# A change to a kernel

A Trainium2 kernel in Tile. Each change is traced through the code before it is run; then its result is given, and at the end why.

## The inputs

The reference program's inputs, by name, type and shape:

~~~text
x: float32 [64, 256, 256]
ctx_1024: float32 [64, 120, 256]
g_xattn: float32 [2]
g_ffn: float32 [2]
L0_xattn_Wq: float32 [1024, 256]
L0_xattn_Wk: float32 [1024, 256]
L0_xattn_Wv: float32 [1024, 256]
L0_xattn_Wo: float32 [256, 1024]
L0_xattn_bo: float32 [256]
L0_ffn_gate_w: float32 [256, 8]
L0_ffn_gate_b: float32 [8]
L0_ffn_expert_w: float32 [8, 256, 256]
L0_ffn_expert_b: float32 [8, 256]
L1_xattn_wq: float32 [256, 256]
L1_xattn_bq: float32 [256]
L1_xattn_wk: float32 [256, 256]
L1_xattn_bk: float32 [256]
L1_xattn_wv: float32 [256, 256]
L1_xattn_bv: float32 [256]
L1_xattn_wo: float32 [256, 256]
L1_xattn_bo: float32 [256]
L1_ffn_router_indices: int32 [512, 2]
L1_ffn_routing_weights: float32 [512, 8]
L1_ffn_gate_up_proj: float32 [8, 256, 512]
L1_ffn_gate_up_proj_bias: float32 [8, 512]
L1_ffn_down_proj: float32 [8, 256, 256]
L1_ffn_down_proj_bias: float32 [8, 256]
~~~

## The kernel

This version passes the check below.

~~~python
from contextlib import ExitStack
import concourse.bass as bass
import concourse.tile as tile
from concourse import mybir
from concourse.masks import make_identity
from concourse._compat import with_exitstack
F32 = mybir.dt.float32
I32 = mybir.dt.int32
AF = mybir.ActivationFunctionType
ALU = mybir.AluOpType
AX = mybir.AxisListType
P = 128
D = 256
NQ = 256
NK = 120
NB = 2
NT = NB * NQ // P
TOK = NB * NQ
CTX = NB * NK
H0, D0 = 16, 64
H1, D1 = 16, 16
NC0 = H0 * D0 // P
NE = 8
VW = 2 * D1
EPS = 1e-5
THRESHOLD = 0.1
ALPHA = 1.702
LIMIT = 7.0
@with_exitstack
def kernel_body(
    ctx: ExitStack,
    tc: tile.TileContext,
    x,
    ctxT,
    g,
    wqT0,
    wkT0,
    wvT0,
    woT0,
    bo0,
    gate_w,
    gate_b,
    expert_w,
    expert_b,
    wq1,
    bq1,
    wk1,
    bk1,
    wv1,
    bv1,
    wo1,
    bo1,
    ridx,
    rw,
    gu_w,
    gu_b,
    dn_w,
    dn_b,
    out,
    n_groups,
):
    nc = tc.nc
    PSUM = bass.MemoryType.PSUM
    const = ctx.enter_context(tc.tile_pool(name="const", bufs=1))
    wp = ctx.enter_context(tc.tile_pool(name="weights", bufs=1))
    xp = ctx.enter_context(tc.tile_pool(name="x", bufs=3))
    cp = ctx.enter_context(tc.tile_pool(name="ctx", bufs=3))
    lnp = ctx.enter_context(tc.tile_pool(name="ln", bufs=2))
    xnp = ctx.enter_context(tc.tile_pool(name="xn", bufs=1))
    t4 = ctx.enter_context(tc.tile_pool(name="t4", bufs=4))
    qp = ctx.enter_context(tc.tile_pool(name="q", bufs=2))
    kp = ctx.enter_context(tc.tile_pool(name="k", bufs=2))
    vp = ctx.enter_context(tc.tile_pool(name="v", bufs=2))
    exp_f = ctx.enter_context(tc.tile_pool(name="exp_f", bufs=4))
    exp_b = ctx.enter_context(tc.tile_pool(name="exp_b", bufs=4))
    atp = ctx.enter_context(tc.tile_pool(name="attnT", bufs=6))
    aop = ctx.enter_context(tc.tile_pool(name="ao", bufs=1))
    bdp = ctx.enter_context(tc.tile_pool(name="bd", bufs=2))
    sm = ctx.enter_context(tc.tile_pool(name="small", bufs=4))
    ps_s = ctx.enter_context(tc.tile_pool(name="ps_s", bufs=2, space=PSUM))
    ps_m = ctx.enter_context(tc.tile_pool(name="ps_m", bufs=4, space=PSUM))
    def mm_psum():
        return ps_m.tile([P, 512], F32, tag="mm", name="mm")
    def t_psum():
        return ps_m.tile([P, 512], F32, tag="mm", name="tp")
    xv = x.rearrange("(b p c) d -> p b (c d)", p=P, c=NQ // P)
    ov = out.rearrange("(b p c) d -> p b (c d)", p=P, c=NQ // P)
    ctxv = ctxT.rearrange("(k p) n -> p k n", p=P)
    def load_group(gi):
        xt = xp.tile([P, NT, D], F32, tag="x", name="xt")
        nc.sync.dma_start(
            out=xt.rearrange("p (b c) d -> p b (c d)", b=NB),
            in_=xv[:, gi * NB : (gi + 1) * NB, :],
        )
        ct = cp.tile([P, 2, CTX], F32, tag="ct", name="ct")
        nc.sync.dma_start(out=ct, in_=ctxv[:, :, gi * CTX : (gi + 1) * CTX])
        return xt, ct
    first = load_group(0)
    def weight(ap, name, k):
        n = ap.shape[-1]
        t = wp.tile([P, k, n], F32, tag=name, name=name)
        nc.sync.dma_start(out=t, in_=ap.rearrange("(k p) n -> p k n", p=P))
        return t
    def rows(ap, name):
        n = ap.shape[-1]
        t = const.tile([P, n], F32, tag=name, name=name)
        nc.sync.dma_start(out=t, in_=ap.partition_broadcast(P))
        return t
    def plain(ap, name, dtype=F32):
        t = const.tile(list(ap.shape), dtype, tag=name, name=name)
        nc.sync.dma_start(out=t, in_=ap)
        return t
    ident = const.tile([P, P], F32, tag="ident", name="ident")
    make_identity(nc, ident)
    mhalf = const.tile([P, NT], F32, tag="mhalf", name="mhalf")
    nc.gpsimd.memset(mhalf, -0.5)
    wk0_s = weight(wkT0, "wk0", 2)
    wv0_s = weight(wvT0, "wv0", 2)
    wq0_s = weight(wqT0, "wq0", 2)
    g_s = rows(g, "g")
    bo0_s = rows(bo0, "bo0")
    wo0_s = weight(woT0, "wo0", NC0)
    gw_s = weight(gate_w, "gw", 2)
    gb_s = rows(gate_b, "gb")
    ew_s = wp.tile([P, 2, NE, D], F32, tag="ew", name="ew")
    for k in range(2):
        nc.sync.dma_start(
            out=ew_s[:, k], in_=expert_w[:, k * P : (k + 1) * P, :].rearrange("e p n -> p e n")
        )
    def padded(ap, name):
        t = const.tile([P, ap.shape[-1]], F32, tag=name, name=name)
        nc.gpsimd.memset(t, 0.0)
        nc.sync.dma_start(out=t[: ap.shape[0], :], in_=ap)
        return t
    eb_s = padded(expert_b, "eb")
    wT = const.tile([P, TOK], F32, tag="wT", name="wT")
    nc.gpsimd.memset(wT, 0.0)
    wq1_s = weight(wq1, "wq1", 2)
    wk1_s = weight(wk1, "wk1", 2)
    wv1_s = weight(wv1, "wv1", 2)
    wo1_s = weight(wo1, "wo1", 2)
    bq1_s = plain(bq1, "bq1")
    bk1_s = plain(bk1, "bk1")
    bv1_s = rows(bv1, "bv1")
    bo1_s = rows(bo1, "bo1")
    tg = const.tile([P, 4], F32, tag="tg", name="tg")
    nc.scalar.activation(tg, g_s, AF.Tanh)
    tg_x0, tg_x1, tg_f0, tg_f1 = (tg[:, i : i + 1] for i in range(4))
    nc.vector.tensor_scalar(bo0_s, bo0_s, tg_x0, None, ALU.mult)
    nc.vector.tensor_scalar(bo1_s, bo1_s, tg_x1, None, ALU.mult)
    hmask8 = const.tile([P, 8], F32, tag="hmask8", name="hmask8")
    nc.gpsimd.memset(hmask8, 1.0)
    nc.gpsimd.affine_select(
        out=hmask8, in_=hmask8, compare_op=ALU.is_ge, fill=0.0,
        base=0, pattern=[[-D1, 8]], channel_multiplier=1,
    )
    nc.gpsimd.affine_select(
        out=hmask8, in_=hmask8, compare_op=ALU.is_ge, fill=0.0,
        base=D1 - 1, pattern=[[D1, 8]], channel_multiplier=-1,
    )
    hmask = const.tile([P, 4], F32, tag="hmask", name="hmask")
    nc.gpsimd.tensor_tensor(hmask, hmask8[:, :4], hmask8[:, 4:], ALU.add)
    vsp = []
    for i in range(2):
        t = const.tile([NK, NB, H1 // 2, 2 * VW], F32, tag=f"vsp{i}", name=f"vsp{i}")
        nc.gpsimd.memset(t, 0.0)
        vsp.append(t)
    def layernorm_T(xt):
        st = lnp.tile([P, NT, 6], F32, tag="st", name="st")
        mv = lnp.tile([P, NT, 2], F32, tag="mv", name="mv")
        for t in range(NT):
            nc.vector.bn_stats(out=st[:, t, :], in_=xt[:, t, :])
            nc.vector.bn_aggr(out=mv[:, t, :], in_=st[:, t, :])
        rstd = lnp.tile([P, NT], F32, tag="rstd", name="rstd")
        nc.gpsimd.tensor_scalar(rstd, mv[:, :, 1], EPS, None, ALU.add)
        nc.gpsimd.tensor_tensor(rstd, rstd, mhalf, ALU.pow)
        yield 0.5
        xn = xnp.tile([P, NT, D], F32, tag="xn", name="xn")
        for t in range(NT):
            nc.vector.tensor_scalar(
                xn[:, t, :], xt[:, t, :], mv[:, t, 0:1], rstd[:, t : t + 1],
                ALU.subtract, ALU.mult,
            )
        yield 0.5
        xnT = t4.tile([P, 2, TOK], F32, tag="t4", name="xnT")
        for k in range(2):
            tp = t_psum()
            for t in range(NT):
                nc.tensor.transpose(
                    tp[:, t * P : (t + 1) * P], xn[:, t, k * P : (k + 1) * P], ident
                )
            nc.scalar.copy(xnT[:, k, :], tp)
            yield 0.5
        return xnT
    def softmax(sp, scale, pool):
        sv = sp[:, :, : 4 * NK].rearrange("p j (c n) -> p j c n", n=NK)
        mx = sm.tile([P, 2, 4], F32, tag="mx", name="mx")
        nc.vector.tensor_reduce(mx, sv, AX.X, ALU.max)
        ex = pool.tile([P, 2, 4, NK], F32, tag="ex", name="ex")
        nc.vector.tensor_tensor(
            ex, sv, mx.unsqueeze(3).to_broadcast([P, 2, 4, NK]), ALU.subtract
        )
        nc.scalar.activation(ex, ex, AF.Exp, scale=scale)
        s = sm.tile([P, 2, 4], F32, tag="sum", name="sum")
        nc.vector.tensor_reduce(s, ex, AX.X, ALU.add)
        nc.vector.reciprocal(s, s)
        nc.gpsimd.tensor_tensor(
            ex, ex, s.unsqueeze(3).to_broadcast([P, 2, 4, NK]), ALU.mult
        )
        return ex
    def transposed(exs, c):
        tp = t_psum()
        for j in range(2):
            for t in range(2):
                o = (j * 2 + t) * P
                nc.tensor.transpose(tp[:NK, o : o + P], exs[t][:, j, c, :], ident)
        aT = atp.tile([NK, 2, NQ], F32, tag="aT", name="aT")
        nc.scalar.copy(aT.rearrange("p j n -> p (j n)"), tp[:NK, :])
        return aT
    def project_out(xt, ts, aoT, w, n, gate):
        ps = mm_psum()
        for i in range(2):
            for c in range(n):
                nc.tensor.matmul(
                    ps[:, i * D : (i + 1) * D],
                    lhsT=aoT[:, c, i * P : (i + 1) * P],
                    rhs=w[:, c, :],
                    start=(c == 0),
                    stop=(c == n - 1),
                )
            if n > 2 and i == 0:
                yield 0.43 * n
        xs = xt[:, ts : ts + 2, :].rearrange("p t d -> p (t d)")
        nc.vector.scalar_tensor_tensor(xs, ps, gate, xs, ALU.mult, ALU.add)
        yield 0.43 * n
    def add_bias(xt, gated_bias):
        nc.gpsimd.tensor_tensor(
            xt, xt, gated_bias.unsqueeze(1).to_broadcast([P, NT, D]), ALU.add
        )
    def context0(ct):
        kT = kp.tile([P, NC0, CTX], F32, tag="kT", name="kT", bufs=1)
        for c2 in range(NC0 // 2):
            ps = mm_psum()
            for i in range(2):
                c = c2 * 2 + i
                for k in range(2):
                    nc.tensor.matmul(
                        ps[:, i * CTX : (i + 1) * CTX],
                        lhsT=wk0_s[:, k, c * P : (c + 1) * P],
                        rhs=ct[:, k, :],
                        start=(k == 0),
                        stop=(k == 1),
                    )
            nc.scalar.copy(
                kT[:, c2 * 2 : c2 * 2 + 2, :].rearrange("p c n -> p (c n)"), ps[:, : 2 * CTX]
            )
            yield 1.6
        vs = []
        for b in range(NB):
            v = vp.tile([NK, H0 * D0], F32, tag="v0", name="v0")
            for n in range(2):
                ps = mm_psum()
                for k in range(2):
                    nc.tensor.matmul(
                        ps[:NK, :],
                        lhsT=ct[:, k, b * NK : (b + 1) * NK],
                        rhs=wv0_s[:, k, n * 512 : (n + 1) * 512],
                        start=(k == 0),
                        stop=(k == 1),
                    )
                nc.scalar.copy(v[:, n * 512 : (n + 1) * 512], ps[:NK, :])
                yield 1.7
            vs.append(v)
        return kT, vs
    def attention0(xt, xnT, kT, vs):
        nch = NC0 // 2
        def queries(b, hf):
            qT = qp.tile([P, nch, NQ], F32, tag="qT", name="qT")
            for c2 in range(nch // 2):
                ps = mm_psum()
                for i in range(2):
                    c = hf * nch + c2 * 2 + i
                    for k in range(2):
                        nc.tensor.matmul(
                            ps[:, i * NQ : (i + 1) * NQ],
                            lhsT=wq0_s[:, k, c * P : (c + 1) * P],
                            rhs=xnT[:, k, b * NQ : (b + 1) * NQ],
                            start=(k == 0),
                            stop=(k == 1),
                        )
                nc.scalar.copy(
                    qT[:, c2 * 2 : c2 * 2 + 2, :].rearrange("p c n -> p (c n)"), ps
                )
                yield 1.7
            return qT
        def scores(b, hf, qT):
            exs = []
            for t in range(2):
                sp = ps_s.tile([P, 2, 512], F32, tag="sp", name="sp")
                for ci in range(nch):
                    for j in range(2):
                        r = slice(j * D0, (j + 1) * D0)
                        nc.tensor.matmul(
                            sp[:, j, ci * NK : (ci + 1) * NK],
                            lhsT=qT[r, ci, t * P : (t + 1) * P],
                            rhs=kT[r, hf * nch + ci, b * NK : (b + 1) * NK],
                            start=True,
                            stop=True,
                        )
                exs.append(softmax(sp, D0**-0.5, exp_f))
                yield 0.9
            return exs
        def attend(b, hf, exs, aoT):
            for c2 in range(nch // 2):
                aTs = []
                for i in range(2):
                    aTs.append(transposed(exs, c2 * 2 + i))
                    yield 0.45
                ps = mm_psum()
                for i in range(2):
                    for j in range(2):
                        h = 2 * (hf * nch + c2 * 2 + i) + j
                        nc.tensor.matmul(
                            ps[j * D0 : (j + 1) * D0, i * NQ : (i + 1) * NQ],
                            lhsT=vs[b][:, h * D0 : (h + 1) * D0],
                            rhs=aTs[i][:, j, :],
                            start=True,
                            stop=True,
                        )
                c = hf * nch + c2 * 2
                nc.scalar.copy(
                    aoT[:, c : c + 2, :], ps.rearrange("p (i n) -> p i n", i=2)
                )
                yield 1.2
        def finish(b, hf, exs):
            yield from attend(b, hf, exs, aoT[b])
            if hf == 1:
                yield from project_out(xt, b * 2, aoT[b], wo0_s, NC0, tg_x0)
        add_bias(xt, bo0_s)
        aoT = {}
        before = None
        for b in range(NB):
            aoT[b] = aop.tile([P, NC0, NQ], F32, tag="ao0", name="ao0")
            for hf in range(2):
                qT = yield from queries(b, hf)
                exs = yield from scores(b, hf, qT)
                if before is not None:
                    yield from finish(*before)
                before = (b, hf, exs)
        yield from finish(*before)
    def add_weighted_bias(xt, w, bias):
        tp = t_psum()
        for t in range(NT):
            nc.tensor.transpose(tp[:NE, t * P : (t + 1) * P], w[:, t, :], ident)
        nc.scalar.copy(wT[:NE, :], tp[:NE, :])
        yield 0.5
        for tt in range(NT // 2):
            ps = mm_psum()
            for i in range(2):
                t = tt * 2 + i
                nc.tensor.matmul(
                    ps[:, i * D : (i + 1) * D],
                    lhsT=wT[:, t * P : (t + 1) * P],
                    rhs=bias,
                    start=True,
                    stop=True,
                )
            xs = xt[:, tt * 2 : tt * 2 + 2, :].rearrange("p t d -> p (t d)")
            nc.vector.tensor_tensor(xs, ps, xs, ALU.add)
            yield 0.9
    def ffn0(xt):
        xnT = yield from layernorm_T(xt)
        ps = mm_psum()
        for t in range(NT):
            for k in range(2):
                nc.tensor.matmul(
                    ps[:, t * NE : (t + 1) * NE],
                    lhsT=xnT[:, k, t * P : (t + 1) * P],
                    rhs=gw_s[:, k, :],
                    start=(k == 0),
                    stop=(k == 1),
                )
        full = [P, NT, NE]
        w = sm.tile(full, F32, tag="w", name="w")
        s = sm.tile([P, NT], F32, tag="ws", name="ws")
        z = sm.tile([P, NT], F32, tag="wz", name="wz")
        wide = s.unsqueeze(2).to_broadcast(full)
        nc.vector.tensor_tensor(
            w, ps[:, : NT * NE].rearrange("p (t e) -> p t e", t=NT),
            gb_s.unsqueeze(1).to_broadcast(full), ALU.add,
        )
        nc.vector.tensor_reduce(s, w, AX.X, ALU.max)
        nc.vector.tensor_tensor(w, w, wide, ALU.subtract)
        nc.scalar.activation(w, w, AF.Exp)
        yield 1.8
        nc.vector.tensor_reduce(s, w, AX.X, ALU.add)
        nc.vector.reciprocal(s, s)
        nc.vector.tensor_tensor(w, w, wide, ALU.mult)
        nc.vector.scalar_tensor_tensor(w, w, THRESHOLD, w, ALU.is_ge, ALU.mult)
        nc.vector.tensor_reduce(s, w, AX.X, ALU.add)
        nc.vector.tensor_scalar(z, s, 0.0, None, ALU.is_equal)
        nc.vector.tensor_tensor(s, s, z, ALU.add)
        nc.vector.reciprocal(s, s)
        nc.vector.tensor_tensor(w, w, wide, ALU.mult)
        nc.vector.tensor_scalar(w, w, tg_f0, None, ALU.mult)
        yield 1.0
        for t in range(NT):
            for e2 in range(NE // 2):
                ps = mm_psum()
                for k in range(2):
                    nc.tensor.matmul(
                        ps,
                        lhsT=xnT[:, k, t * P : (t + 1) * P],
                        rhs=ew_s[:, k, e2 * 2 : e2 * 2 + 2, :].rearrange("p e n -> p (e n)"),
                        start=(k == 0),
                        stop=(k == 1),
                    )
                for i in range(2):
                    e = e2 * 2 + i
                    nc.vector.scalar_tensor_tensor(
                        xt[:, t, :], ps[:, i * D : (i + 1) * D], w[:, t, e : e + 1],
                        xt[:, t, :], ALU.mult, ALU.add,
                    )
                yield 1.7
            if t == 0:
                yield from add_weighted_bias(xt, w, eb_s)
    def context1(ct, v):
        ps = mm_psum()
        for m in range(2):
            for k in range(2):
                nc.tensor.matmul(
                    ps[:, m * CTX : (m + 1) * CTX],
                    lhsT=wk1_s[:, k, m * P : (m + 1) * P],
                    rhs=ct[:, k, :],
                    start=(k == 0),
                    stop=(k == 1),
                )
        kT = kp.tile([P, 2, CTX], F32, tag="kT1", name="kT1", bufs=1)
        for m in range(2):
            nc.scalar.activation(
                kT[:, m, :], ps[:, m * CTX : (m + 1) * CTX], AF.Identity,
                bias=bk1_s[:, m : m + 1],
            )
        yield 1.6
        ps = mm_psum()
        for b in range(NB):
            for k in range(2):
                nc.tensor.matmul(
                    ps[:NK, b * D : (b + 1) * D],
                    lhsT=ct[:, k, b * NK : (b + 1) * NK],
                    rhs=wv1_s[:, k, :],
                    start=(k == 0),
                    stop=(k == 1),
                )
        pv = ps[:NK, :].rearrange("p (b r i d) -> p b r i d", b=NB, i=2, d=D1)
        bv = bv1_s[:NK, :].rearrange("p (r i d) -> p r i d", i=2, d=D1)
        for i in range(2):
            for b in range(NB):
                o = i * (VW + D1)
                nc.vector.tensor_tensor(
                    v[:, b, :, o : o + D1], pv[:, b, :, i, :], bv[:, :, i, :], ALU.add
                )
        yield 1.7
        return kT
    def attention1(xt, kT, v):
        xnT = yield from layernorm_T(xt)
        qT = t4.tile([P, 2, TOK], F32, tag="t4", name="qT1")
        for m in range(2):
            ps = mm_psum()
            for k in range(2):
                nc.tensor.matmul(
                    ps,
                    lhsT=wq1_s[:, k, m * P : (m + 1) * P],
                    rhs=xnT[:, k, :],
                    start=(k == 0),
                    stop=(k == 1),
                )
            nc.scalar.activation(qT[:, m, :], ps, AF.Identity, bias=bq1_s[:, m : m + 1])
            yield 1.7
        aoT = t4.tile([P, 2, TOK], F32, tag="t4", name="ao1")
        add_bias(xt, bo1_s)
        def scores(b, m):
            kbd = bdp.tile([P, 4, NK], F32, tag="kbd", name="kbd")
            nc.gpsimd.tensor_tensor(
                kbd,
                kT[:, m, b * NK : (b + 1) * NK].unsqueeze(1).to_broadcast([P, 4, NK]),
                hmask.unsqueeze(2).to_broadcast([P, 4, NK]),
                ALU.mult,
            )
            exs = []
            for t in range(2):
                o = b * NQ + t * P
                sp = ps_s.tile([P, 2, 512], F32, tag="sp", name="sp")
                for j in range(2):
                    r = slice(j * 64, (j + 1) * 64)
                    nc.tensor.matmul(
                        sp[:, j, : 4 * NK],
                        lhsT=qT[r, m, o : o + P],
                        rhs=kbd[r].rearrange("p h n -> p (h n)"),
                        start=True,
                        stop=True,
                    )
                exs.append(softmax(sp, D1**-0.5, exp_b))
                yield 0.8
            return exs
        def attend(b, m, exs):
            aTs = []
            for c in range(4):
                aTs.append(transposed(exs, c))
                yield 0.45
            ps = mm_psum()
            for c in (0, 2, 1, 3):
                for j in range(2):
                    r, i = j * 2 + c // 2, c % 2
                    nc.tensor.matmul(
                        ps[r * VW : (r + 1) * VW, :NQ],
                        lhsT=v[:, b, m * 4 + r, i * VW : (i + 1) * VW],
                        rhs=aTs[c][:, j, :],
                        start=(i == 0),
                        stop=(i == 1),
                    )
            nc.scalar.copy(aoT[:, m, b * NQ : (b + 1) * NQ], ps[:, :NQ])
            yield 1.2
        def finish(b, m, exs):
            yield from attend(b, m, exs)
            if m == 1:
                yield from project_out(
                    xt, b * 2, aoT[:, :, b * NQ : (b + 1) * NQ], wo1_s, 2, tg_x1
                )
        before = None
        for b in range(NB):
            for m in range(2):
                exs = yield from scores(b, m)
                if before is not None:
                    yield from finish(*before)
                before = (b, m, exs)
        yield from finish(*before)
    def ffn1(xt):
        shape = [P, NT, NE]
        idx = sm.tile([P, NT, 2], I32, tag="idx", name="idx", bufs=1)
        rws = sm.tile(shape, F32, tag="rws", name="rws", bufs=1)
        for b in range(NB):
            tb = slice(b * NQ, (b + 1) * NQ)
            nc.sync.dma_start(
                out=idx[:, b * 2 : b * 2 + 2, :], in_=ridx[tb, :].rearrange("(p c) k -> p c k", p=P)
            )
            nc.sync.dma_start(
                out=rws[:, b * 2 : b * 2 + 2, :], in_=rw[tb, :].rearrange("(p c) e -> p c e", p=P)
            )
        gub_s = plain(gu_b, "gub")
        dnb_s = padded(dn_b, "dnb")
        lane_i = sm.tile([P, NE], I32, tag="lane_i", name="lane_i", bufs=1)
        nc.gpsimd.iota(lane_i, pattern=[[1, NE]], base=0, channel_multiplier=0)
        lane = sm.tile([P, NE], F32, tag="lane", name="lane", bufs=1)
        nc.vector.tensor_copy(lane, lane_i)
        idxf = sm.tile([P, NT, 2], F32, tag="idxf", name="idxf", bufs=1)
        nc.vector.tensor_copy(idxf, idx)
        w = sm.tile(shape, F32, tag="w1", name="w1", bufs=1)
        hit = sm.tile(shape, F32, tag="hit", name="hit", bufs=1)
        for k, o in enumerate((w, hit)):
            nc.vector.tensor_tensor(
                o, lane.unsqueeze(1).to_broadcast(shape),
                idxf[:, :, k : k + 1].to_broadcast(shape), ALU.is_equal,
            )
        nc.vector.tensor_tensor(w, w, hit, ALU.add)
        nc.vector.tensor_tensor(w, w, rws, ALU.mult)
        nc.vector.tensor_scalar(w, w, tg_f1, None, ALU.mult)
        xnT = yield from layernorm_T(xt)
        yield from add_weighted_bias(xt, w, dnb_s)
        for e in range(NE):
            gu = exp_b.tile([P, 2, 2, D], F32, tag="ex", name="gu")
            nc.sync.dma_start(out=gu, in_=gu_w[e].rearrange("(k p) s n -> p k s n", p=P))
            dn = cp.tile([P, 2, D], F32, tag="ct", name="dn")
            nc.sync.dma_start(out=dn, in_=dn_w[e].rearrange("(k p) n -> p k n", p=P))
            hT = t4.tile([P, 2, TOK], F32, tag="t4", name="hT")
            for m in range(2):
                pss = []
                for s in range(2):
                    ps = mm_psum()
                    for k in range(2):
                        nc.tensor.matmul(
                            ps,
                            lhsT=gu[:, k, s, m * P : (m + 1) * P],
                            rhs=xnT[:, k, :],
                            start=(k == 0),
                            stop=(k == 1),
                        )
                    pss.append(ps)
                gate = atp.tile([P, TOK], F32, tag="aT", name="gate")
                up = atp.tile([P, TOK], F32, tag="aT", name="up")
                sig = atp.tile([P, TOK], F32, tag="aT", name="sig")
                nc.vector.tensor_scalar(
                    gate, pss[0], gub_s[:, e, 0, m : m + 1], LIMIT, ALU.add, ALU.min
                )
                nc.vector.tensor_scalar(
                    up, pss[1], gub_s[:, e, 1, m : m + 1], LIMIT, ALU.add, ALU.min
                )
                nc.vector.tensor_scalar(up, up, -LIMIT, 1.0, ALU.max, ALU.add)
                nc.scalar.activation(sig, gate, AF.Sigmoid, scale=ALPHA)
                nc.vector.tensor_tensor(gate, gate, sig, ALU.mult)
                nc.vector.tensor_tensor(hT[:, m, :], up, gate, ALU.mult)
                yield 3.4
            for tt in range(NT // 2):
                ps = mm_psum()
                for i in range(2):
                    t = tt * 2 + i
                    for m in range(2):
                        nc.tensor.matmul(
                            ps[:, i * D : (i + 1) * D],
                            lhsT=hT[:, m, t * P : (t + 1) * P],
                            rhs=dn[:, m, :],
                            start=(m == 0),
                            stop=(m == 1),
                        )
                for i in range(2):
                    t = tt * 2 + i
                    nc.vector.scalar_tensor_tensor(
                        xt[:, t, :], ps[:, i * D : (i + 1) * D], w[:, t, e : e + 1],
                        xt[:, t, :], ALU.mult, ALU.add,
                    )
                yield 1.7
    def front(xt, ct):
        xnT = yield from layernorm_T(xt)
        kT, vs = yield from context0(ct)
        yield from attention0(xt, xnT, kT, vs)
    def back(gi, xt, ct):
        kT = yield from context1(ct, vsp[gi % 2])
        yield from ffn0(xt)
        yield from attention1(xt, kT, vsp[gi % 2])
        if gi == 0:
            yield from ffn1(xt)
        nc.sync.dma_start(
            out=ov[:, gi * NB : (gi + 1) * NB, :],
            in_=xt.rearrange("p (b c) d -> p b (c d)", b=NB),
        )
    def together(*stages):
        live = [[0.0, i, g, total] for i, (g, total) in enumerate(stages)]
        while live:
            s = min(live)
            try:
                s[0] += next(s[2]) / s[3]
            except StopIteration:
                live.remove(s)
    FRONT, BACK, FIRST = 66.0, 63.0, 105.0
    loaded = {0: first}
    for gi in range(n_groups + 1):
        stages = []
        if gi + 1 < n_groups:
            loaded[gi + 1] = load_group(gi + 1)
        if gi > 0:
            stages.append((back(gi - 1, *loaded.pop(gi - 1)), FIRST if gi == 1 else BACK))
        if gi < n_groups:
            stages.append((front(*loaded[gi]), FRONT))
        together(*stages)
def _laid_out(i):
    import numpy as np
    c = np.ascontiguousarray
    a = {k: np.asarray(v) for k, v in i.items()}
    def columns(v):
        return c(v.reshape(-1, P).T)
    gu = a["L1_ffn_gate_up_proj"]
    gub = a["L1_ffn_gate_up_proj_bias"]
    return {
        "x": c(a["x"].reshape(-1, D)),
        "ctxT": c(a["ctx_1024"].reshape(-1, D).T),
        "g": np.concatenate([a["g_xattn"], a["g_ffn"]]),
        "wqT0": c(a["L0_xattn_Wq"].T),
        "wkT0": c(a["L0_xattn_Wk"].T),
        "wvT0": c(a["L0_xattn_Wv"].T),
        "woT0": c(a["L0_xattn_Wo"].T),
        "bo0": c(a["L0_xattn_bo"]),
        "gate_w": c(a["L0_ffn_gate_w"]),
        "gate_b": c(a["L0_ffn_gate_b"]),
        "expert_w": c(a["L0_ffn_expert_w"]),
        "expert_b": c(a["L0_ffn_expert_b"]),
        "wq1": c(a["L1_xattn_wq"]),
        "bq1": columns(a["L1_xattn_bq"]),
        "wk1": c(a["L1_xattn_wk"]),
        "bk1": columns(a["L1_xattn_bk"]),
        "wv1": c(a["L1_xattn_wv"]),
        "bv1": c(a["L1_xattn_bv"]),
        "wo1": c(a["L1_xattn_wo"]),
        "bo1": c(a["L1_xattn_bo"]),
        "ridx": c(a["L1_ffn_router_indices"]),
        "rw": c(a["L1_ffn_routing_weights"]),
        "gu_w": c(gu.reshape(NE, D, D, 2).transpose(0, 1, 3, 2)),
        "gu_b": c(gub.reshape(NE, 2, P, 2).transpose(2, 0, 3, 1)),
        "dn_w": c(a["L1_ffn_down_proj"]),
        "dn_b": c(a["L1_ffn_down_proj_bias"]),
    }
def _program(arrays, n_tokens, n_groups):
    import concourse.bacc as bacc
    nc = bacc.Bacc("TRN2", target_bir_lowering=False, num_devices=1)
    args = [
        nc.dram_tensor(f"in_{k}", v.shape, mybir.dt.from_np(v.dtype), kind="ExternalInput").ap()
        for k, v in arrays.items()
    ]
    args.append(nc.dram_tensor("out_x", (n_tokens, D), F32, kind="ExternalOutput").ap())
    with tile.TileContext(nc) as tc:
        kernel_body(tc, *args, n_groups=n_groups)
    return nc
def kernel(**inputs):
    from concourse.bass_utils import run_bass_kernel_spmd
    arrays = _laid_out(inputs)
    n = arrays["x"].shape[0]
    nc = _program(arrays, n, n // TOK)
    r = run_bass_kernel_spmd(nc, [{f"in_{k}": v for k, v in arrays.items()}], core_ids=[0])
    return r.results[0]["out_x"].reshape(n // NQ, NQ, D)
~~~

## The check

Each version is built for the chip and then run in the instruction-level simulator with its race detector on. The run must end, and the outputs must be finite and agree with the reference within bounds. A version can fail by a data race, a semaphore race, a deadlock, NaN or inf, wrong values, a read of memory that it has not written, or a refusal by the build. The simulator fills memory that was never written with NaN and refuses most reads of bytes that still belong to an earlier tile. Tile gives a tile its slot at its first write; tiles of one tag take their slots in the order in which the code first writes them, while other ready work may be reordered; a deadlock over slots is found when the kernel is built. The race detector takes semaphore waits and drains, with what follows from them, as order. Queue order serves between TensorE's matmuls and transposes, except in the row-tile case below; on another engine it does not order a compute instruction's write after an earlier compute instruction's read, whatever the distance. It also counts as data races, when nothing orders them, two engines on one PSUM bank and 32-partition quadrant, reads included; two matmuls from different row tiles of one tiling mode into one bank and quadrant; and two Pool instructions in which different Q7 cores both read or both write the same 16 partitions, the cores being counted from each operand's start partition. A wait on an engine's compute instruction covers its earlier compute instructions. Most reads of SBUF or PSUM bytes last written under another tensor's name are refused, padding included.

## Change 1, to the kernel above

~~~diff
--- before.py
+++ after.py
@@ -1,4 +1,5 @@
 from contextlib import ExitStack
+from itertools import product
 import concourse.bass as bass
 import concourse.tile as tile
 from concourse import mybir
@@ -73,7 +74,7 @@
     vp = ctx.enter_context(tc.tile_pool(name="v", bufs=2))
     exp_f = ctx.enter_context(tc.tile_pool(name="exp_f", bufs=4))
     exp_b = ctx.enter_context(tc.tile_pool(name="exp_b", bufs=4))
-    atp = ctx.enter_context(tc.tile_pool(name="attnT", bufs=6))
+    atp = ctx.enter_context(tc.tile_pool(name="attnT", bufs=8))
     aop = ctx.enter_context(tc.tile_pool(name="ao", bufs=1))
     bdp = ctx.enter_context(tc.tile_pool(name="bd", bufs=2))
     sm = ctx.enter_context(tc.tile_pool(name="small", bufs=4))
@@ -158,8 +159,10 @@
         out=hmask8, in_=hmask8, compare_op=ALU.is_ge, fill=0.0,
         base=D1 - 1, pattern=[[D1, 8]], channel_multiplier=-1,
     )
-    hmask = const.tile([P, 4], F32, tag="hmask", name="hmask")
-    nc.gpsimd.tensor_tensor(hmask, hmask8[:, :4], hmask8[:, 4:], ALU.add)
+    hmask = const.tile([P, 2], F32, tag="hmask", name="hmask")
+    nc.gpsimd.tensor_tensor(hmask, hmask8[:, 0:2], hmask8[:, 2:4], ALU.add)
+    nc.gpsimd.tensor_tensor(hmask, hmask, hmask8[:, 4:6], ALU.add)
+    nc.gpsimd.tensor_tensor(hmask, hmask, hmask8[:, 6:8], ALU.add)
     vsp = []
     for i in range(2):
         t = const.tile([NK, NB, H1 // 2, 2 * VW], F32, tag=f"vsp{i}", name=f"vsp{i}")
@@ -208,12 +211,12 @@
             ex, ex, s.unsqueeze(3).to_broadcast([P, 2, 4, NK]), ALU.mult
         )
         return ex
-    def transposed(exs, c):
+    def score_psum():
+        return [ps_s.tile([P, 2, 512], F32, tag="sp", name="sp") for _ in range(2)]
+    def transposed(blocks):
         tp = t_psum()
-        for j in range(2):
-            for t in range(2):
-                o = (j * 2 + t) * P
-                nc.tensor.transpose(tp[:NK, o : o + P], exs[t][:, j, c, :], ident)
+        for o, block in enumerate(blocks):
+            nc.tensor.transpose(tp[:NK, o * P : (o + 1) * P], block, ident)
         aT = atp.tile([NK, 2, NQ], F32, tag="aT", name="aT")
         nc.scalar.copy(aT.rearrange("p j n -> p (j n)"), tp[:NK, :])
         return aT
@@ -294,44 +297,48 @@
                 yield 1.7
             return qT
         def scores(b, hf, qT):
-            exs = []
-            for t in range(2):
-                sp = ps_s.tile([P, 2, 512], F32, tag="sp", name="sp")
-                for ci in range(nch):
-                    for j in range(2):
+            sps = score_psum()
+            for u in (1, 0):
+                for i in range(2):
+                    ci = u * 2 + i
+                    for t, j in product(range(2), range(2)):
+                        o = (t * 2 + i) * NK
                         r = slice(j * D0, (j + 1) * D0)
                         nc.tensor.matmul(
-                            sp[:, j, ci * NK : (ci + 1) * NK],
+                            sps[u][:, j, o : o + NK],
                             lhsT=qT[r, ci, t * P : (t + 1) * P],
                             rhs=kT[r, hf * nch + ci, b * NK : (b + 1) * NK],
                             start=True,
                             stop=True,
                         )
-                exs.append(softmax(sp, D0**-0.5, exp_f))
-                yield 0.9
+            exs = {u: softmax(sps[u], D0**-0.5, exp_f) for u in (1, 0)}
+            yield 1.8
             return exs
         def attend(b, hf, exs, aoT):
+            aTs = {}
+            for c in reversed(range(nch)):
+                ex = exs[c // 2]
+                aTs[c] = transposed(
+                    [ex[:, j, t * 2 + c % 2, :] for j in range(2) for t in range(2)]
+                )
+                yield 0.45
+            pss = [mm_psum() for _ in range(nch // 2)]
+            for c in range(nch):
+                for j in range(2):
+                    h = 2 * (hf * nch + c) + j
+                    nc.tensor.matmul(
+                        pss[c // 2][j * D0 : (j + 1) * D0, c % 2 * NQ : (c % 2 + 1) * NQ],
+                        lhsT=vs[b][:, h * D0 : (h + 1) * D0],
+                        rhs=aTs[c][:, j, :],
+                        start=True,
+                        stop=True,
+                    )
             for c2 in range(nch // 2):
-                aTs = []
-                for i in range(2):
-                    aTs.append(transposed(exs, c2 * 2 + i))
-                    yield 0.45
-                ps = mm_psum()
-                for i in range(2):
-                    for j in range(2):
-                        h = 2 * (hf * nch + c2 * 2 + i) + j
-                        nc.tensor.matmul(
-                            ps[j * D0 : (j + 1) * D0, i * NQ : (i + 1) * NQ],
-                            lhsT=vs[b][:, h * D0 : (h + 1) * D0],
-                            rhs=aTs[i][:, j, :],
-                            start=True,
-                            stop=True,
-                        )
                 c = hf * nch + c2 * 2
                 nc.scalar.copy(
-                    aoT[:, c : c + 2, :], ps.rearrange("p (i n) -> p i n", i=2)
-                )
-                yield 1.2
+                    aoT[:, c : c + 2, :], pss[c2].rearrange("p (i n) -> p i n", i=2)
+                )
+            yield 2.2
         def finish(b, hf, exs):
             yield from attend(b, hf, exs, aoT[b])
             if hf == 1:
@@ -480,42 +487,43 @@
         aoT = t4.tile([P, 2, TOK], F32, tag="t4", name="ao1")
         add_bias(xt, bo1_s)
         def scores(b, m):
-            kbd = bdp.tile([P, 4, NK], F32, tag="kbd", name="kbd")
+            kbd = bdp.tile([P, 2, NK], F32, tag="kbd", name="kbd")
             nc.gpsimd.tensor_tensor(
                 kbd,
-                kT[:, m, b * NK : (b + 1) * NK].unsqueeze(1).to_broadcast([P, 4, NK]),
-                hmask.unsqueeze(2).to_broadcast([P, 4, NK]),
+                kT[:, m, b * NK : (b + 1) * NK].unsqueeze(1).to_broadcast([P, 2, NK]),
+                hmask.unsqueeze(2).to_broadcast([P, 2, NK]),
                 ALU.mult,
             )
-            exs = []
+            sps = score_psum()
             for t in range(2):
                 o = b * NQ + t * P
-                sp = ps_s.tile([P, 2, 512], F32, tag="sp", name="sp")
-                for j in range(2):
-                    r = slice(j * 64, (j + 1) * 64)
+                for r in range(4):
+                    rows = slice(r * VW, (r + 1) * VW)
                     nc.tensor.matmul(
-                        sp[:, j, : 4 * NK],
-                        lhsT=qT[r, m, o : o + P],
-                        rhs=kbd[r].rearrange("p h n -> p (h n)"),
+                        sps[r // 2][:, r % 2, t * 2 * NK : (t + 1) * 2 * NK],
+                        lhsT=qT[rows, m, o : o + P],
+                        rhs=kbd[rows].rearrange("p h n -> p (h n)"),
                         start=True,
                         stop=True,
                     )
-                exs.append(softmax(sp, D1**-0.5, exp_b))
-                yield 0.8
+            exs = [softmax(sp, D1**-0.5, exp_b) for sp in sps]
+            yield 1.0
             return exs
         def attend(b, m, exs):
             aTs = []
-            for c in range(4):
-                aTs.append(transposed(exs, c))
+            for r in range(4):
+                ex = exs[r // 2]
+                aTs.append(
+                    transposed([ex[:, r % 2, t * 2 + i, :] for i in range(2) for t in range(2)])
+                )
                 yield 0.45
             ps = mm_psum()
-            for c in (0, 2, 1, 3):
-                for j in range(2):
-                    r, i = j * 2 + c // 2, c % 2
+            for i in range(2):
+                for r in reversed(range(4)):
                     nc.tensor.matmul(
                         ps[r * VW : (r + 1) * VW, :NQ],
                         lhsT=v[:, b, m * 4 + r, i * VW : (i + 1) * VW],
-                        rhs=aTs[c][:, j, :],
+                        rhs=aTs[r][:, i, :],
                         start=(i == 0),
                         stop=(i == 1),
                     )
~~~

### Trace

1. Hunks in order.
- Import of `product`.
- `atp` ring, tag "aT": 6 to 8 slots.
- `hmask` becomes [P, 2], the sum of four column pairs of `hmask8`, three Pool instructions.
- `score_psum()` makes two "sp" tiles at once (`ps_s`, 2 slots of 2 banks); `transposed` takes a list of four blocks.
- attention0 `scores`: `sps[u]` holds channel pair u, written in order u = 1, 0; softmax in the same order; one yield.
- attention0 `attend`: four "aT" tiles held together, two "mm" tiles `pss`, copies at the end.
- attention1 `scores`: `kbd` [P, 2, NK]; four 32-row matmuls per t into `sps[r // 2][:, r % 2]`.
- attention1 `attend`: one aT per head pair r; loop over i outside, r reversed inside.

2. SBUF space, bytes per partition; the growth is 2 × 2048 = 4096.
- Weights: wk0, wv0, wq0, wo0 8192 each = 32768; gw 64; ew 16384; four L1 weights 8192. Sum 57408.
- const: ident 512, wT 2048, vsp 2 × (2·8·64·4 = 4096) = 8192, bo0, eb, bv1, bo1, dnb 5 × 1024 = 5120, gub 128, eight small tiles about 250. Sum about 16200.
- x 3 × 4096 = 12288; ct 3 × 2048 (the size of `dn`) = 6144; ln about 400; xn 4096; t4 4 × 4096 = 16384.
- qT 2 × 4096 = 8192; kT 7680 + kT1 1920; v0 2 × 4096 = 8192.
- exp_f 4 × 3840 = 15360; exp_b 4 × 4096 (`gu`) = 16384; aT 8 × 2048 = 16384; ao0 8192; kbd 2 × 960 = 1920; small about 1500.
Total about 198,600 bytes, 194 KiB. The Trainium skill, "SBUF — State Buffer", puts the usable size near 208 KiB. The margin is about 14 KiB. PSUM stays 4 + 4 = 8 banks.

3. `hmask`. `hmask8[p, c]` is 1 where 16c ≤ p ≤ 16c + 15. Column 0 sums c = 0, 2, 4, 6 and column 1 sums c = 1, 3, 5, 7, so `hmask[p, i]` is 1 where (p // 16) % 2 == i. All operands start at partition 0 over 128 partitions, so each Q7 core reads what it wrote. The first add writes `hmask` before the second reads it.

4. attention0 `scores` indices. `o = (t * 2 + i) * NK` gives 0, 240 for i = 0 and 120, 360 for i = 1; columns 0..479 of both banks are written, which is the range `sp[:, :, : 4 * NK]` reads. Bank j receives only row tile `j * D0`, so no bank gets two row tiles within a tile. Every matmul is `start=True, stop=True` on disjoint columns; cleared bits leave data in place. In `attend`, c = 3 reads `exs[1][:, j, t*2 + 1]`, which was written by u = 1, i = 1, ci = 3. The list order j outer, t inner puts block (j, t) at `(j*2+t)*P`, matching `aT[:, j, :]`. For c = 1, j = 1, hf = 1: h = 2·5 + 1 = 11, output `pss[0][64:128, 256:512]`, copied to `aoT[:, 5]`. Indices agree.

5. Can the reversed write order of "sp" deadlock? Slots are given at first write: `sps[1]` first, then `sps[0]`. Softmax frees them in the order `(1, 0)`. No yield stands between `score_psum()` and the two softmax calls in either stage, so the two slots are taken and their readers written in one stretch; the other stage never holds an "sp" tile across a yield. The softmax needs an "ex" slot: at trip (b, hf) = (0, 1), two tiles of `before` plus two new make 4 = bufs; at (1, 0) the oldest two were read by `finish(0, 0)`, written earlier. The ring suffices through the last trip.

6. "aT" count. Front `attend` now holds up to 4 tiles across yields; attention1 `attend` holds up to 4. Interleaved, at most 4 + 4 = 8 are live. `ffn1` takes `gate`, `up`, `sig` and finishes with them before `yield 3.4`: 4 + 3 = 7. With `bufs=8` a slot whose readers come earlier in the code always exists.

7. "mm" count. `pss` are two tiles written and copied out before `yield 2.2`. The only tile held across a yield is the `ps` of `project_out` with n = 8, which belongs to front itself. Tiles of `transposed` are freed by their own copy. At most 3 of 4 are live. `pss[0]` and `pss[1]` are separate banks, and Tile orders each copy after its matmuls.

8. "ao0" has one slot. `aoT[1]` is first written in `finish(1, 0)`, after `finish(0, 1)` has written `project_out` for b = 0; the change leaves that order alone.

9. attention1 `scores`. Operands start at partitions 0, 32, 64, 96 with K = 32, M = 128; `qT[rows]` and `kbd[rows]` start on the same partition. The Trainium skill, "TensorE: Matmul & The Clock Gate", allows row tile positions at these four starts and describes four K = 32 row tiles run together. Is it a race across row tiles? "PSUM — Partial Sum Buffer" warns that different row tiles must not write one bank. Here r = 0 goes to `sps[0]` bank 0, r = 1 to `sps[0]` bank 1, r = 2 and 3 to the two banks of `sps[1]`; t = 1 repeats the same map at columns 240..479. Each bank of 512 fp32 sees one row tile. On slot reuse the next writer may be another row tile, but it waits on the release of the earlier tile, which follows the softmax reads on VectorE, which waited on the earlier matmuls. That chain orders the writes.

10. attention1 values. Rows 32r..32r+31 hold heads 2r and 2r+1 of chunk m; `kbd[rows, i]` keeps head 2r + i. Column block `t*2 + i` is that head for token tile t. In `attend`, r = 3 reads `exs[1][:, 1, t*2+i]`, and list order i outer, t inner makes `aTs[3][:, i, :]` head 6 + i. `v[:, b, m*4+r, 0:32]` has head 2r in columns 0..15 and zeros after; `32:64` has zeros then head 2r+1 at 48..63 (`o = i * (VW + D1)`). Four groups share one bank, but r = 3, 2, 1, 0 write quadrants 3, 2, 1, 0; each `start` clears only its own quadrant, so i = 1 accumulates. All use row tile 0. The local name `rows` shadows the helper only inside `scores`.

11. Weighing. Space fits, the "sp", "ex", "aT" and "mm" rings cover their live counts, and the indices agree with the old head mapping. The riskiest new access is the four-row-tile write into "sp", closed by `sps[r // 2][:, r % 2, ...]`, one bank per row tile; next is the aT ring, exactly full at 8. The version is expected to pass.

Verdict before the run: it passes the check (chance of passing: 77 in 100).

### Result

The version passed the check. It also gave the right result on a Trainium2 chip.

## Why change 1 passed

A near version failed with a data race:

~~~text
PsumBankConflict: PSUM bank conflict (core 0): PE WRITE(sp_1068) and the earlier PE WRITE(sp_1068) both use PSUM bank 0, partitions 0-31, and nothing orders them: the earlier instruction is PE instruction #429 and engine PE is only synchronized with PE instructions through #414. PSUM collision: two Tensor Engine matmuls from different row tiles (stationary operands at SBUF partitions 32 and 0, tiling mode 32x128) write the same PSUM bank quadrant (partitions 0-127 and 0-127) without ordering. The PE array runs different row tiles of one tiling mode concurrently; on trn2 this is NRT error 1004 (PSUM_COLLISION) at 4 or more fp32 columns per matmul and silently wrong sums at 1-2 columns.
[cut]
~~~

From that version to this one (the hunks that bear on the fault; 5 others are left out):

~~~diff
--- before.py
+++ after.py
@@ -492,35 +496,35 @@
             )
             sps = score_psum()
-            for half in range(2):
-                for t in (1, 0):
-                    for j in range(2):
-                        i = (half + t) % 2
-                        r = slice((j * 2 + i) * VW, (j * 2 + i + 1) * VW)
-                        o = b * NQ + t * P
-                        nc.tensor.matmul(
-                            sps[t][:, j, i * 2 * NK : (i + 1) * 2 * NK],
-                            lhsT=qT[r, m, o : o + P],
-                            rhs=kbd[r].rearrange("p h n -> p (h n)"),
-                            start=True,
-                            stop=True,
-                        )
-            exs = {t: softmax(sps[t], D1**-0.5, exp_b) for t in (1, 0)}
+            for t in range(2):
+                o = b * NQ + t * P
+                for r in range(4):
+                    rows = slice(r * VW, (r + 1) * VW)
+                    nc.tensor.matmul(
+                        sps[r // 2][:, r % 2, t * 2 * NK : (t + 1) * 2 * NK],
+                        lhsT=qT[rows, m, o : o + P],
+                        rhs=kbd[rows].rearrange("p h n -> p (h n)"),
+                        start=True,
+                        stop=True,
+                    )
+            exs = [softmax(sp, D1**-0.5, exp_b) for sp in sps]
             yield 1.0
             return exs
         def attend(b, m, exs):
             aTs = []
-            for c in range(4):
-                aTs.append(transposed(exs, c))
+            for r in range(4):
+                ex = exs[r // 2]
+                aTs.append(
+                    transposed([ex[:, r % 2, t * 2 + i, :] for i in range(2) for t in range(2)])
+                )
                 yield 0.45
             ps = mm_psum()
-            for c in (3, 1, 2, 0):
-                for j in range(2):
-                    r, i = j * 2 + c // 2, c % 2
+            for i in range(2):
+                for r in reversed(range(4)):
                     nc.tensor.matmul(
                         ps[r * VW : (r + 1) * VW, :NQ],
                         lhsT=v[:, b, m * 4 + r, i * VW : (i + 1) * VW],
-                        rhs=aTs[c][:, j, :],
-                        start=(i == 1),
-                        stop=(i == 0),
+                        rhs=aTs[r][:, i, :],
+                        start=(i == 0),
+                        stop=(i == 1),
                     )
             nc.scalar.copy(aoT[:, m, b * NQ : (b + 1) * NQ], ps[:, :NQ])
~~~

The change turns the attention1 score matmuls into 32-row tiles: `rows = slice(r * VW, (r + 1) * VW)` starts at partitions 0, 32, 64, 96, and each matmul writes all 128 partitions. The Trainium skill, "PSUM — Partial Sum Buffer", states that different row tiles may not write one bank at the same time, and the message says the same: queue order on TensorE does not cover that pair.

The line that keeps it right is `sps[r // 2][:, r % 2, t * 2 * NK : (t + 1) * 2 * NK]`. Each `[:, j]` of an "sp" tile is 512 fp32, one bank, so four row tiles get four banks, and t only moves the columns (0..239, 240..479).

The near version wrote `sps[t][:, j, i * 2 * NK : (i + 1) * 2 * NK]` with rows `(j * 2 + i) * VW`. For t = 1, j = 0, half 0 gives i = 1 (partition 32) and half 1 gives i = 0 (partition 0), both into one bank of `sps[1]`. That fits the message: one tile `sp_1068`, bank 0, partitions 32 and 0, mode 32x128; whether it is `sps[1]` or `sps[0]`, where the same two partitions meet in the other order, the message does not settle. Disjoint columns did not protect it.

The trace in hindsight. The forecast was right. Step 9 decided it: it mapped r = 0..3 to four banks and tested the map against the row-tile rule, the very rule the near version broke. No step that the verdict rests on was found false. Step 2's growth of 4096 bytes is wrong as a net figure: `kbd` shrinks from 2 × 1920 to 2 × 960 bytes, so the net growth is about 2170, while the total in that step does count the new `kbd`. Step 2's "small about 1500" and "about 400" were estimates; the build accepted the space. Step 9's order on slot reuse rested on how Tile releases a tile, which is not printed; the race detector reported nothing there. The result also bears out step 6's count of the "aT" ring at 4 + 4 = 8, which step 11 named as the next risk, since the build found no deadlock.

To carry over. When a change narrows a matmul's contraction to 32- or 64-row slices, list for each PSUM bank the start partitions of the `lhsT` operands that write it between waits or drains; more than one start of one tiling mode per bank and quadrant is a collision even on disjoint columns.
